# Pacing the Pool engine's indirect row gathers with a small scratch memset in the gather loop, plus the SBUF buffer it writes

A Trainium2 kernel in raw Bass, reviewed for correctness before it was run.

## The reference

~~~python
import numpy as np
import jax
import jax.numpy as jnp
def _softmax(x, axis=-1):
    return jax.nn.softmax(x, axis=axis)
def _gelu(x):
    return jax.nn.gelu(x, approximate=True)
def _silu(x):
    return jax.nn.silu(x)
def _sigmoid(x):
    return jax.nn.sigmoid(x)
def _layernorm(x, axis=-1, eps=1e-05):
    m = jnp.mean(x, axis=axis, keepdims=True)
    v = jnp.var(x, axis=axis, keepdims=True)
    return (x - m) / jnp.sqrt(v + eps)
def _scatter_add(tgt, idx, src, axis=0):
    return tgt.at[idx].add(src)
def _segment_sum(src, seg, n):
    return jax.ops.segment_sum(src, seg, n)
kernel_name = 'mk_audio_tower_d2_tok_audfeat512_r4_1dc763'
def setup_inputs(seed: int=0):
    np.random.seed(seed)
    _w = jnp.asarray
    def _rec_inputs():
        import jax
        import jax.numpy as jnp
        _rk = jax.random.key(seed)
        x = -0.0003702 + 0.999946 * jax.random.normal(jax.random.fold_in(_rk, 1), (64, 256, 64), jnp.float32)
        return x
    x = _rec_inputs()
    def _L0_tok_setup():
        import jax, jax.numpy as jnp
        import numpy as np
        CONTEXT_LEN = 3
        SUBSAMPLING = 3
        key = jax.random.key(seed)
        k1, k2, k3 = jax.random.split(key, 3)
        B, T, D = (32, 500, 64)
        OUT = 128
        x = jax.random.normal(k1, (B, T, D), dtype=jnp.float32)
        weight = jax.random.normal(k2, (OUT, D * CONTEXT_LEN), dtype=jnp.float32)
        weight = weight * (1.0 / np.sqrt(D * CONTEXT_LEN * OUT).astype(np.float32))
        bias = jax.random.normal(k3, (1, OUT), dtype=jnp.float32)
        return {'x': x, 'weight': weight, 'bias': bias}
    _L0_tok_all = _L0_tok_setup()
    _L0_tok_in = {k: v for k, v in _L0_tok_all.items() if k in ('weight', 'bias')}
    del _L0_tok_all
    def _L0_attn_setup():
        import jax, jax.numpy as jnp
        import numpy as np
        import math
        D_MODEL = 128
        key = jax.random.key(seed)
        k1, k2, k3 = jax.random.split(key, 3)
        X = jax.random.normal(k1, (4, 2048, D_MODEL), dtype=jnp.float32)
        s = 1.0 / math.sqrt(D_MODEL)
        W_v = jax.random.uniform(k2, (D_MODEL, D_MODEL), dtype=jnp.float32, minval=-s, maxval=s)
        W_theta = jax.random.uniform(k3, (D_MODEL, D_MODEL), dtype=jnp.float32, minval=-s, maxval=s)
        return {'X': X, 'W_v': W_v, 'W_theta': W_theta}
    _L0_attn_all = _L0_attn_setup()
    _L0_attn_in = {k: v for k, v in _L0_attn_all.items() if k in ('W_v', 'W_theta')}
    del _L0_attn_all
    def _L0_ffn_setup():
        import jax, jax.numpy as jnp
        import numpy as np
        import math
        D_MODEL = 128
        N_EXPERTS = 128
        TOP_K = 8
        N_HEADS = 8
        D_KEYS = 128
        HALF = D_KEYS // 2
        N_BATCH, T_SEQ = (2, 512)
        key = jax.random.key(seed)
        k1, k2, k3, k4, k5, k6 = jax.random.split(key, 6)
        queries = jax.random.normal(k1, (N_BATCH, T_SEQ, D_MODEL), dtype=jnp.float32)
        bound_q = 1.0 / math.sqrt(D_MODEL)
        Wq = jax.random.uniform(k2, (N_HEADS * D_KEYS, D_MODEL), minval=-bound_q, maxval=bound_q, dtype=jnp.float32)
        bq = jax.random.uniform(k3, (N_HEADS * D_KEYS,), minval=-bound_q, maxval=bound_q, dtype=jnp.float32)
        bound_k = 1.0 / math.sqrt(HALF)
        keys = jax.random.uniform(k4, (N_HEADS, 2, N_EXPERTS, HALF), minval=-bound_k, maxval=bound_k, dtype=jnp.float32)
        std = D_MODEL ** (-0.5)
        w_down_embed = std * jax.random.normal(k5, (N_EXPERTS * N_EXPERTS, D_MODEL), dtype=jnp.float32)
        w_up_embed = std * jax.random.normal(k6, (N_EXPERTS * N_EXPERTS, D_MODEL), dtype=jnp.float32)
        return {'queries': queries, 'Wq': Wq, 'bq': bq, 'keys': keys, 'w_down_embed': w_down_embed, 'w_up_embed': w_up_embed}
    _L0_ffn_all = _L0_ffn_setup()
    _L0_ffn_in = {k: v for k, v in _L0_ffn_all.items() if k in ('Wq', 'bq', 'keys', 'w_down_embed', 'w_up_embed')}
    del _L0_ffn_all
    def _L1_attn_setup():
        import jax, jax.numpy as jnp
        import numpy as np
        EPS = 0.001
        HEADS = 8
        DIM_HEAD = 64
        def _causal_linear_attn_bucket1(q, k, v):
            d = q.shape[-1]
            q = jax.nn.softmax(q, axis=-1) * d ** (-0.5)
            k = jnp.exp(k)
            k_cumsum = jnp.cumsum(k, axis=2)
            context = jnp.cumsum(k[..., :, None] * v[..., None, :], axis=2)
            D_inv = 1.0 / jnp.clip(jnp.einsum('bhnd,bhnd->bhn', k_cumsum, q), EPS, None)
            attn = jnp.einsum('bhnd,bhnde,bhn->bhne', q, context, D_inv)
            return attn
        key = jax.random.key(seed)
        ks = jax.random.split(key, 6)
        b, t, qd = (2, 512, 128)
        inner = HEADS * DIM_HEAD
        x = jax.random.normal(ks[0], (b, t, qd), dtype=jnp.float32)
        scale = 0.02
        Wq = scale * jax.random.normal(ks[1], (qd, inner), dtype=jnp.float32)
        Wk = scale * jax.random.normal(ks[2], (qd, inner), dtype=jnp.float32)
        Wv = scale * jax.random.normal(ks[3], (qd, inner), dtype=jnp.float32)
        Wo = scale * jax.random.normal(ks[4], (inner, qd), dtype=jnp.float32)
        bo = jnp.zeros((qd,), dtype=jnp.float32)
        return {'x': x, 'Wq': Wq, 'Wk': Wk, 'Wv': Wv, 'Wo': Wo, 'bo': bo}
    _L1_attn_all = _L1_attn_setup()
    _L1_attn_in = {k: v for k, v in _L1_attn_all.items() if k in ('Wq', 'Wk', 'Wv', 'Wo', 'bo')}
    del _L1_attn_all
    def _L1_ffn_setup():
        import jax, jax.numpy as jnp
        import numpy as np
        B, S, D = (32, 128, 128)
        E, H, O, K = (8, 512, 128, 2)
        key = jax.random.key(seed)
        ks = jax.random.split(key, 5)
        sc = lambda k, shape, scale: jax.random.normal(k, shape, jnp.float32) * scale
        return {'x': sc(ks[0], (B, S, D), 1.0), 'attn_w': sc(ks[1], (D, 1), 0.05), 'attn_b': jnp.zeros((1,), jnp.float32), 'gate_w': sc(ks[2], (D, E), 0.05), 'gate_b': jnp.zeros((E,), jnp.float32), 'w1': sc(ks[3], (E, D, H), 0.02), 'b1': jnp.zeros((E, H), jnp.float32), 'w2': sc(ks[4], (E, H, O), 0.02), 'b2': jnp.zeros((E, O), jnp.float32)}
    _L1_ffn_all = _L1_ffn_setup()
    _L1_ffn_in = {k: v for k, v in _L1_ffn_all.items() if k in ('attn_w', 'attn_b', 'gate_w', 'gate_b', 'w1', 'b1', 'w2', 'b2')}
    del _L1_ffn_all
    return {'x': x, 'L0_tok_weight': _L0_tok_in['weight'], 'L0_tok_bias': _L0_tok_in['bias'], 'L0_attn_W_v': _L0_attn_in['W_v'], 'L0_attn_W_theta': _L0_attn_in['W_theta'], 'L0_ffn_Wq': _L0_ffn_in['Wq'], 'L0_ffn_bq': _L0_ffn_in['bq'], 'L0_ffn_keys': _L0_ffn_in['keys'], 'L0_ffn_w_down_embed': _L0_ffn_in['w_down_embed'], 'L0_ffn_w_up_embed': _L0_ffn_in['w_up_embed'], 'L1_attn_Wq': _L1_attn_in['Wq'], 'L1_attn_Wk': _L1_attn_in['Wk'], 'L1_attn_Wv': _L1_attn_in['Wv'], 'L1_attn_Wo': _L1_attn_in['Wo'], 'L1_attn_bo': _L1_attn_in['bo'], 'L1_ffn_attn_w': _L1_ffn_in['attn_w'], 'L1_ffn_attn_b': _L1_ffn_in['attn_b'], 'L1_ffn_gate_w': _L1_ffn_in['gate_w'], 'L1_ffn_gate_b': _L1_ffn_in['gate_b'], 'L1_ffn_w1': _L1_ffn_in['w1'], 'L1_ffn_b1': _L1_ffn_in['b1'], 'L1_ffn_w2': _L1_ffn_in['w2'], 'L1_ffn_b2': _L1_ffn_in['b2']}
def reference(x, L0_tok_weight, L0_tok_bias, L0_attn_W_v, L0_attn_W_theta, L0_ffn_Wq, L0_ffn_bq, L0_ffn_keys, L0_ffn_w_down_embed, L0_ffn_w_up_embed, L1_attn_Wq, L1_attn_Wk, L1_attn_Wv, L1_attn_Wo, L1_attn_bo, L1_ffn_attn_w, L1_ffn_attn_b, L1_ffn_gate_w, L1_ffn_gate_b, L1_ffn_w1, L1_ffn_b1, L1_ffn_w2, L1_ffn_b2):
    import jax
    import jax.numpy as jnp
    def _L0_tok_ref(x, weight, bias):
        import jax, jax.numpy as jnp
        import numpy as np
        CONTEXT_LEN = 3
        SUBSAMPLING = 3
        B, T, D = x.shape
        l = CONTEXT_LEN
        N = T - l + 1
        spliced = jnp.concatenate([x[:, i:i + N, :] for i in range(l)], axis=-1)
        spliced = spliced[:, ::SUBSAMPLING, :]
        return jnp.einsum('bnk,ok->bno', spliced, weight) + bias[0]
    def _L0_attn_ref(X, W_v, W_theta):
        import jax, jax.numpy as jnp
        import numpy as np
        import math
        D_MODEL = 128
        n = X.shape[1]
        d = X.shape[2]
        XW_v = X @ W_v.T
        theta_X = X @ W_theta.T
        first_term = jnp.mean(XW_v, axis=1, keepdims=True)
        kv = jnp.einsum('bnd,bne->bde', theta_X, XW_v)
        second_term = X @ kv / (n * math.sqrt(d))
        return first_term + second_term
    def _L0_ffn_ref(queries, Wq, bq, keys, w_down_embed, w_up_embed):
        import jax, jax.numpy as jnp
        import numpy as np
        import math
        D_MODEL = 128
        N_EXPERTS = 128
        TOP_K = 8
        N_HEADS = 8
        D_KEYS = 128
        HALF = D_KEYS // 2
        N_BATCH, T_SEQ = (2, 512)
        N, T, D = queries.shape
        H, E, K = (N_HEADS, N_EXPERTS, TOP_K)
        q_tok = queries.reshape(-1, D)
        qh = q_tok @ Wq.T + bq
        qh = qh.reshape(-1, H, 2, HALF)
        sub_scores = jnp.einsum('nhcf,hcef->nhce', qh, keys)
        s, idx = jax.lax.top_k(sub_scores, K)
        all_scores = (s[:, :, 0, :, None] + s[:, :, 1, None, :]).reshape(-1, H, K * K)
        all_idx = (idx[:, :, 0, :, None] * E + idx[:, :, 1, None, :]).reshape(-1, H, K * K)
        best_s, best_pos = jax.lax.top_k(all_scores, K)
        indices = jnp.take_along_axis(all_idx, best_pos, axis=-1)
        w_down = w_down_embed[indices]
        w_up = w_up_embed[indices]
        x = jnp.einsum('nd,nhkd->nhk', q_tok, w_down)
        x = jax.nn.gelu(x)
        vals = x * jax.nn.softmax(best_s, axis=-1)
        out = jnp.einsum('nhk,nhkd->nd', vals, w_up)
        return out.reshape(N, T, D)
    def _L1_attn_ref(x, Wq, Wk, Wv, Wo, bo):
        import jax, jax.numpy as jnp
        import numpy as np
        EPS = 0.001
        HEADS = 8
        DIM_HEAD = 64
        def _causal_linear_attn_bucket1(q, k, v):
            d = q.shape[-1]
            q = jax.nn.softmax(q, axis=-1) * d ** (-0.5)
            k = jnp.exp(k)
            k_cumsum = jnp.cumsum(k, axis=2)
            context = jnp.cumsum(k[..., :, None] * v[..., None, :], axis=2)
            D_inv = 1.0 / jnp.clip(jnp.einsum('bhnd,bhnd->bhn', k_cumsum, q), EPS, None)
            attn = jnp.einsum('bhnd,bhnde,bhn->bhne', q, context, D_inv)
            return attn
        b, t, _ = x.shape
        q = x @ Wq
        k = x @ Wk
        v = x @ Wv
        split = lambda z: z.reshape(b, t, HEADS, DIM_HEAD).transpose(0, 2, 1, 3)
        q, k, v = (split(q), split(k), split(v))
        attn = _causal_linear_attn_bucket1(q, k, v)
        attn = attn.transpose(0, 2, 1, 3).reshape(b, t, HEADS * DIM_HEAD)
        return attn @ Wo + bo
    def _L1_ffn_ref(x, attn_w, attn_b, gate_w, gate_b, w1, b1, w2, b2):
        import jax, jax.numpy as jnp
        import numpy as np
        B, S, D = (32, 128, 128)
        E, H, O, K = (8, 512, 128, 2)
        scores = x @ attn_w + attn_b
        aw = jax.nn.softmax(scores, axis=1)
        pooled = jnp.sum(x * aw, axis=1)
        gates = jax.nn.softmax(pooled @ gate_w + gate_b, axis=-1)
        _, idx = jax.lax.top_k(gates, K)
        mask = jnp.sum(jax.nn.one_hot(idx, E, dtype=gates.dtype), axis=-2)
        g = gates * mask
        g = g / (jnp.sum(g, axis=-1, keepdims=True) + 1e-09)
        h = jax.nn.gelu(jnp.einsum('bsd,edh->ebsh', x, w1) + b1[:, None, None, :], approximate=False)
        eo = jax.nn.gelu(jnp.einsum('ebsh,eho->ebso', h, w2) + b2[:, None, None, :], approximate=False)
        return jnp.einsum('ebso,be->bso', eo, g)
    h = _L0_tok_ref(x, L0_tok_weight, L0_tok_bias)
    h = h + _L0_attn_ref(_layernorm(h, axis=-1), L0_attn_W_v, L0_attn_W_theta)
    h = h + _L0_ffn_ref(_layernorm(h, axis=-1), L0_ffn_Wq, L0_ffn_bq, L0_ffn_keys, L0_ffn_w_down_embed, L0_ffn_w_up_embed)
    h = h + _L1_attn_ref(_layernorm(h, axis=-1), L1_attn_Wq, L1_attn_Wk, L1_attn_Wv, L1_attn_Wo, L1_attn_bo)
    h = h + _L1_ffn_ref(_layernorm(h, axis=-1), L1_ffn_attn_w, L1_ffn_attn_b, L1_ffn_gate_w, L1_ffn_gate_b, L1_ffn_w1, L1_ffn_b1, L1_ffn_w2, L1_ffn_b2)
    return h
_drawn_inputs = setup_inputs
def setup_inputs(seed=0):
    import zlib
    import numpy as np
    out = dict(_drawn_inputs(seed))
    spreads = {'L1_attn_bo': (0.0, 0.1),
     'L1_ffn_gate_b': (0.0, 0.8),
     'L1_ffn_b1': (0.0, 0.8),
     'L1_ffn_b2': (0.0, 0.278)}
    factors = {'L0_ffn_bq': 3.468,
     'L1_attn_Wq': 8.0,
     'L1_attn_Wk': 8.0,
     'L1_ffn_attn_w': 8.0,
     'L1_ffn_gate_w': 3.295,
     'L1_ffn_w1': 3.634,
     'L1_ffn_w2': 3.327}
    for name, (base, spread) in spreads.items():
        noise = np.random.default_rng([zlib.crc32(name.encode()), seed]).standard_normal(out[name].shape)
        drawn = base * np.exp(spread * noise) if base else spread * noise
        out[name] = jnp.asarray(drawn.astype(out[name].dtype))
    for name, factor in factors.items():
        out[name] = (out[name] * factor).astype(out[name].dtype)
    return out
~~~

## The kernel before

This version passed the check below.

Parts that the change does not touch are left out, as marked.

~~~python
from collections import namedtuple
from contextlib import ExitStack
import concourse.bass as bass
from concourse import mybir
F32 = mybir.dt.float32
BF16 = mybir.dt.bfloat16
I32 = mybir.dt.int32
U32 = mybir.dt.uint32
ALU = mybir.AluOpType
ACT = mybir.ActivationFunctionType
AX = mybir.AxisListType
B, FRAMES, FEAT = 64, 256, 64
CTX = 3
N = 85
D = 128
KIN = CTX * FEAT // 2
HEADS, EXP, TOPK = 8, 128, 8
ROW = 2 * D
LH, LD = 8, 64
E, HID = 8, 512
HB = HID // D
LN_EPS = 1e-5
CLIP = 1e-3
DEN_EPS = 1e-9
NB = 3
GROUPS = B // NB
REST = B - GROUPS * NB
GT = NB * N
TURNS = GROUPS // 4
HALF = EXP // 2
CH = 4
NCH = HALF // CH
ROUND = 8
UNITS = 4
UR = HEADS * TOPK // UNITS
SCALED = UR - 4
QSUM = 384
MAGIC = 0x5F3759DF
NEWTON = 3
EO = 2
USES = 3 * E
def tower(nc, xg, xl, tok_w, tok_b, wv_t, wth_t, pq_w, pq_b, pkeys, table, aq, ak, av, ao, abo,
          pool_w, pool_b, gate_w, gate_b, w1, b1, w2, b2, out, out_last):
    ctx = ExitStack()
    with ctx:
        def sb(name, shape, dt=F32):
            return ctx.enter_context(nc.sbuf_tensor(name, shape, dt))
        def bank(name):
            return ctx.enter_context(nc.psum_tensor(name, [128, 512], F32))
        def sem(name):
            return ctx.enter_context(nc.semaphore(name))
        tok_ws = sb("tok_ws", [KIN, 2, D])
        wv_s = sb("wv_s", [D, D])
        wth_s = sb("wth_s", [D, D])
        ck = sb("ck", [D, 2 * HEADS * EXP])
        aq_s = sb("aq_s", [D, LH * LD])
        ak_s = sb("ak_s", [D, LH * LD])
        av_s = sb("av_s", [D, LH * LD])
        ao_s = sb("ao_s", [D, HB, D])
        pool_ws = sb("pool_ws", [D, 1])
        pool_bs = sb("pool_bs", [1, 1])
        gate_ws = sb("gate_ws", [D, E])
        gate_bs = sb("gate_bs", [1, E])
        w1_b = sb("w1_b", [D, 2, HID])
        w2_b = sb("w2_b", [D, 2, HB, D])
        b1_s = sb("b1_s", [D, E, HB])
        b2_s = sb("b2_s", [D, E])
        ident = sb("ident", [128, 128])
        ones = sb("ones", [128, 128])
        mean_col = sb("mean_col", [N, 1])
        causal = sb("causal", [N, N])
        iota8 = sb("iota8", [128, 8])
        halves = sb("halves", [D, 2])
        own_batch = sb("own_batch", [NB, NB, E])
        h0 = sb("h0", [N, NB, D])
        gv = sb("gv", [D, NB, D])
        z0 = gv[0:N, :, :]
        mixed = sb("mixed", [D, NB * D + GT])
        gram = mixed[:, 0:NB * D].rearrange("p (b d) -> p b d", b=NB)
        z0t = mixed[:, NB * D:NB * D + GT].rearrange("p (b n) -> p b n", b=NB)
        x_s = mixed[0:KIN, 0:2 * GT].rearrange("p (c n) -> p c n", c=2)
        zmean = sb("zmean", [D, NB])
        kv = gram
        h1 = h0
        st0 = sb("st0", [N, NB, 6])
        mv0 = sb("mv0", [N, NB, 2])
        nw0 = sb("nw0", [N, 4, NB])
        h1p = sb("h1p", [128, 2, D])
        hres = sb("hres", [128, 4, D])
        q_s = sb("q_s", [128, D])
        qt_s = sb("qt_s", [D, 128])
        st1 = sb("st1", [128, 6])
        mv1 = sb("mv1", [128, 2])
        nw1 = sb("nw1", [128, 5, 1])
        sc = sb("sc", [128, 2 * HEADS, EXP])
        s8 = sb("s8", [128, 2 * HEADS, TOPK])
        i8 = sb("i8", [128, 2 * HEADS, TOPK], U32)
        i8f = sb("i8f", [128, 2 * HEADS, TOPK])
        pair = sc[:, 0:4, :].rearrange("p a (b c) -> p (a b) c", c=64).rearrange("p h (k l) -> p h k l", k=TOPK)
        best = sb("best", [128, HEADS, TOPK])
        pos = sb("pos", [128, HEADS, TOPK], U32)
        found = sb("found", [128, 4, HEADS * TOPK])
        ab = found[:, 0:2, :].bitcast(U32)
        hit = sc[:, 4:12, :].rearrange("p a (b c) -> p (a b) c", c=64).rearrange("p h (k l) -> p h k l", k=TOPK)
        iab = found[:, 2:4, :]
        idx = sb("idx", [128, 3, HEADS * TOPK], U32)
        es = s8[:, 0:HEADS, :]
        den = sb("den", [128, 2, HEADS])
        smh = sb("smh", [128, 3, HEADS * TOPK])
        ring = sb("ring", [128, UNITS, UR, ROW])
        spare = ring[0:1, 2:4, :, :].rearrange("p u k d -> p (u k d)")
        cb = spare[:, 0:2048]
        cbr = spare[:, 2048:4096]
        cbp = spare[:, 4096:7168].bitcast(BF16).rearrange("p (a n) -> p a n", a=3)
        xu = sb("xu", [128, UR])
        th = sb("th", [128, UR])
        vu = sb("vu", [128, UNITS, UR])
        h2p = sb("h2p", [128, 2, D])
        h2 = sb("h2", [N, NB, D])
        h2d = sb("h2d", [N, NB, D])
        st2 = sb("st2", [N, NB, 6])
        mv2 = sb("mv2", [N, NB, 2])
        nw2 = sb("nw2", [N, 4, NB])
        z2 = sb("z2", [N, NB, D])
        z2t = sb("z2t", [D, GT])
        kt = sb("kt", [D, HB, GT])
        mx = sb("mx", [N, NB, LH])
        qe_all = sb("qe_all", [128, NB, LH, LD])
        qe = qe_all[0:N, :, :, :]
        below = qe_all[96:99, :, :, :].rearrange("p b h d -> p (b h d)")
        cb3 = below[:, 0:HEADS * EXP].bitcast(BF16)
        ones3 = below[:, 1280:1280 + 64].bitcast(BF16)
        tok_bs = below[0:1, 1024:1024 + D]
        abo_s = below[0:1, 1152:1152 + D]
        vx = sb("vx", [N, NB, LH, LD + 1])
        qt = sb("qt", [D, NB, HB, N])
        sm = sb("sm", [N, 2, HB, N])
        dn = sb("dn", [N, NB, 3, LH])
        at_s = qe
        att = qt
        z3 = z2
        z3t = sb("z3t", [D, NB, N])
        row = sb("row", [1, NB * D])
        rmean = row[:].rearrange("p (b d) -> p b d", b=NB)
        pw = row[:, 0:NB * N].rearrange("p (b n) -> p b n", b=NB)
        pmx = sb("pmx", [1, 2, NB])
        pz = z2t[:].rearrange("p (b n) -> p b n", b=NB)
        pooled = sb("pooled", [D, NB])
        gl = sb("gl", [NB, 6, E])
        g1 = sb("g1", [NB, 4])
        gi = sb("gi", [NB, E], U32)
        gd = sb("gd", [NB, NB, E])
        gb = sb("gb", [D, NB, E])
        ht = sb("ht", [D, 3, 2, GT])
        eo = sb("eo", [D, EO, NB, N])
        h3t = sb("h3t", [D, NB, N])
        acc = sb("acc", [D, NB, N])
        gs = sb("gs", [128, HALF, 128])
        tb = sb("tb", [128, 4, CH, D])
        hot1 = sb("hot1", [128, 2, ROUND // 2, EXP])
        hot2 = sb("hot2", [128, 2, ROUND // 2, 2, HALF])
        pick = sb("pick", [128, 3, HEADS * TOPK])
        cols = sb("cols", [128, 2, 64])
        own = sb("own", [128, 2, 64])
        qd = sb("qd", [D, 128])
        wk = gs[:].rearrange("p i n -> p (i n)")[:, 0:(E - 2) * 2 * HID].rearrange("p (e h) -> p e h", e=E - 2)
        turned = nc.dram_tensor("turned", [2 * NCH * D, CH * EXP], F32, kind="Internal").ap()
        A = [bank("bank_s0"), bank("bank_s1")]
        U = bank("bank_u")
        Q = bank("bank_q")
        G = [bank("bank_l0"), bank("bank_l1")]
        X = [bank("bank_x0"), bank("bank_x1")]
        qrep = Q[:, 0:3 * D].rearrange("p (j d) -> p j d", j=3)
        iota = Q[:, 3 * D:4 * D]
        qtp = A[0][:, 0:128]
        tokens_loaded = sem("tokens_loaded")
        loaded = sem("loaded")
        late_loaded = sem("late_loaded")
        split_moved = sem("split_moved")
        consts = sem("consts")
        pool_order = sem("pool_order")
        setup_ps = sem("setup_ps")
        setup_ck = sem("setup_ck")
        setup_cb = sem("setup_cb")
        setup_dve = sem("setup_dve")
        x_in = sem("x_in")
        a_tok = sem("a_tok")
        a_h0 = sem("a_h0")
        a_dve = sem("a_dve")
        a_z0 = sem("a_z0")
        a_gram_ps = sem("a_gram_ps")
        a_gram = sem("a_gram")
        a_gv_ps = sem("a_gv_ps")
        a_gv = sem("a_gv")
        a_kv_ps = sem("a_kv_ps")
        a_kv = sem("a_kv")
        a_out_ps = sem("a_out_ps")
        a_h1 = sem("a_h1")
        packed = sem("packed")
        q_dve = sem("q_dve")
        t_dve = sem("t_dve")
        t_q = sem("t_q")
        t_qt_ps = sem("t_qt_ps")
        t_qt = sem("t_qt")
        t_qrep = sem("t_qrep")
        t_kept = sem("t_kept")
        t_sc_ps = sem("t_sc_ps")
        t_sc = sem("t_sc")
        t_idx = sem("t_idx")
        t_es = sem("t_es")
        t_ee = sem("t_ee")
        gathered = [sem(f"gathered{u}") for u in range(UNITS)]
        u_arg = sem("u_arg")
        u_th = sem("u_th")
        u_v = sem("u_v")
        u_up = sem("u_up")
        u_first = sem("u_first")
        u_fused = sem("u_fused")
        u_sum = sem("u_sum")
        t_red = sem("t_red")
        t_h2 = sem("t_h2")
        unpacked = [sem(f"unpacked{j}") for j in range(2)]
        unpacked_d = sem("unpacked_d")
        rows_in = [sem(f"rows_in{c}") for c in range(8)]
        rows_ps = sem("rows_ps")
        rows_out = sem("rows_out")
        rows_kept = [sem(f"rows_kept{c}") for c in range(8)]
        d_pick = sem("d_pick")
        d_tab = [sem(f"d_tab{c}") for c in range(4)]
        d_used = sem("d_used")
        d_ps = sem("d_ps")
        d_act = sem("d_act")
        d_eq = sem("d_eq")
        d_hot = sem("d_hot")
        d_dve = sem("d_dve")
        w_in = [sem(f"w_in{e}") for e in range(2)]
        w_kept = [sem(f"w_kept{e}") for e in range(2, E)]
        l_dve = sem("l_dve")
        l_z2 = sem("l_z2")
        l_z2t_ps = sem("l_z2t_ps")
        l_z2t = sem("l_z2t")
        l_q_ps = sem("l_q_ps")
        l_qs = sem("l_qs")
        l_qe = sem("l_qe")
        l_k_ps = sem("l_k_ps")
        l_k = sem("l_k")
        l_v_ps = sem("l_v_ps")
        l_v = sem("l_v")
        l_qt_ps = sem("l_qt_ps")
        l_qt = sem("l_qt")
        l_s_ps = sem("l_s_ps")
        l_s = sem("l_s")
        l_a_ps = sem("l_a_ps")
        l_a = sem("l_a")
        l_at_ps = sem("l_at_ps")
        l_at = sem("l_at")
        l_o_ps = sem("l_o_ps")
        l_h3 = sem("l_h3")
        l_z3 = sem("l_z3")
        l_z3t_ps = sem("l_z3t_ps")
        l_z3t = sem("l_z3t")
        l_h3t = sem("l_h3t")
        r_sc_ps = sem("r_sc_ps")
        r_sub = sem("r_sub")
        r_exp = sem("r_exp")
        r_aw = sem("r_aw")
        r_aw_ps = sem("r_aw_ps")
        r_pool = sem("r_pool")
        r_gate_ps = sem("r_gate_ps")
        r_gsub = sem("r_gsub")
        r_gexp = sem("r_gexp")
        r_dve = sem("r_dve")
        r_gd = sem("r_gd")
        r_gb_ps = sem("r_gb_ps")
        r_gb = sem("r_gb")
        x_ps = sem("x_ps")
        x_out = sem("x_out")
        m_acc = sem("m_acc")
        stored = sem("stored")
        carried = sem("carried")
        EARLY = 5 * 16
        LATE = 12 * 16
        NCONST = 12
        def expert_uses():
            uses = []
            for e in range(E):
                uses += [("hidden", e, 0)] + ([("out", e - 1, 0)] if e else []) + [("hidden", e, 1)]
            return uses + [("out", E - 1, 0)]
        uses = expert_uses()
        assert len(uses) == USES
        place = {use: i for i, use in enumerate(uses)}
        def uses_between(lo, hi):
            return list(enumerate(uses))[place["hidden", lo, 0] if lo < E else USES:place["hidden", hi, 0] if hi < E else USES]
        def first(v):
            return isinstance(v, int) and v <= 0
        def batches(g):
            return 0 if first(g) else g * NB - (NB - REST)
        def moves(g):
            return 0 if first(g) else g * 64 - 48
        class Chain:
            def __init__(self, eng, s, turn, per, short=None):
                short = per if short is None else short
                self.eng, self.s, self.n = eng, s, 0
                self.per = short if first(turn) else per
                self.base = 0 if first(turn) else turn * per - (per - short)
            def did(self, ins):
                ins.then_inc(self.s, 1)
                self.n += 1
            def wait(self, back=0):
# ... lines 310 to 476 left out
                    down_rows(0, c)
            def keep_weights():
                sp.wait_ge(d_used, TURNS * 4 * NCH)
                for e in range(2, E):
                    sp.dma_start(wk[:, e - 2, 0:HID], w1[:, e * HID:e * HID + HID]).then_inc(w_kept[e - 2], 16)
                    sp.dma_start(wk[:, e - 2, HID:2 * HID], w2[:, e * HID:e * HID + HID]).then_inc(w_kept[e - 2], 16)
            r, n = steps["R", 0], steps["N", 0]
            d_0, e_0, f_0, g_0 = steps["D", 0], steps["E", 0], steps["F", 0], steps["G", 0]
            d_1, e_1, f_1, g_1 = steps["D", 1], steps["E", 1], steps["F", 1], steps["G", 1]
            d_2, e_2, f_2, g_2 = steps["D", 2], steps["E", 2], steps["F", 2], steps["G", 2]
            d_3, e_3, f_3, g_3 = steps["D", 3], steps["E", 3], steps["F", 3], steps["G", 3]
            d_4, e_4, f_4, g_4 = steps["D", 4], steps["E", 4], steps["F", 4], steps["G", 4]
            one, two, three = steps["1", TURNS], steps["2", TURNS], steps["3", TURNS]
            late_loads()
            load(r)
            more_table_rows(8, 24)
            load(n)
            more_table_rows(24, 26)
            pack_rows(r)
            more_table_rows(26, 32)
            first_down_rows()
            unpack_first(n)
            load_ahead(n)
            pack_rows(n)
            load(e_0)
            pack_rows(d_0)
            unpack_second(n)
            unpack_first(d_0)
            store_out(d_0)
            unpack_first(e_0)
            load(f_0)
            pack_rows(e_0)
            feed(0, 0, 0, 8)
            unpack_second(e_0)
            feed(0, 0, 8, 12)
            store_out(e_0)
            feed(0, 0, 12, 16)
            unpack_first(f_0)
            load(g_0)
            pack_rows(f_0)
            unpack_second(f_0)
            feed(0, 1, 0, 16)
            unpack_first(g_0)
            unpack_dense(d_1)
            load_ahead(g_0)
            pack_rows(g_0)
            load(e_1)
            store_out(g_0)
            pack_rows(d_1)
            unpack_second(g_0)
            unpack_first(d_1)
            store_out(d_1)
            unpack_first(e_1)
            load(f_1)
            pack_rows(e_1)
            feed(1, 0, 0, 12)
            unpack_second(e_1)
            feed(1, 0, 12, 15)
            store_out(e_1)
            feed(1, 0, 15, 16)
            unpack_first(f_1)
            load(g_1)
            pack_rows(f_1)
            store_out(f_1)
            unpack_second(f_1)
            unpack_first(g_1)
            load_ahead(g_1)
            pack_rows(g_1)
            load(e_2)
            store_out(g_1)
            feed(1, 1, 0, 3)
            unpack_second(g_1)
            feed(1, 1, 3, 16)
            unpack_dense(d_2)
            pack_rows(d_2)
            unpack_first(d_2)
            store_out(d_2)
            unpack_first(e_2)
            load(f_2)
            pack_rows(e_2)
            feed(2, 0, 0, 9)
            store_out(e_2)
            feed(2, 0, 9, 16)
            unpack_second(e_2)
            unpack_first(f_2)
            load(g_2)
            pack_rows(f_2)
            unpack_second(f_2)
            store_out(f_2)
            unpack_first(g_2)
            load_ahead(g_2)
            pack_rows(g_2)
            feed(2, 1, 0, 2)
            load(e_3)
            feed(2, 1, 2, 5)
            unpack_second(g_2)
            feed(2, 1, 5, 8)
            store_out(g_2)
            feed(2, 1, 8, 16)
            unpack_dense(d_3)
            pack_rows(d_3)
            unpack_first(d_3)
            unpack_first(e_3)
            store_out(d_3)
            load(f_3)
            pack_rows(e_3)
            feed(3, 0, 0, 11)
            store_out(e_3)
            feed(3, 0, 11, 15)
            unpack_second(e_3)
            feed(3, 0, 15, 16)
            unpack_first(f_3)
            load(g_3)
            pack_rows(f_3)
            store_out(f_3)
            unpack_second(f_3)
            unpack_first(g_3)
            load_ahead(g_3)
            pack_rows(g_3)
            load(e_4)
            feed(3, 1, 0, 4)
            unpack_second(g_3)
            feed(3, 1, 4, 5)
            store_out(g_3)
            feed(3, 1, 5, 16)
            unpack_dense(d_4)
            pack_rows(d_4)
            unpack_first(d_4)
            unpack_first(e_4)
            store_out(d_4)
            load(f_4)
            pack_rows(e_4)
            feed(4, 0, 0, 6)
            store_out(e_4)
            feed(4, 0, 6, 9)
            unpack_second(e_4)
            feed(4, 0, 9, 12)
            unpack_first(f_4)
            feed(4, 0, 12, 16)
            pack_rows(f_4)
            unpack_second(f_4)
            store_out(f_4)
            unpack_first(g_4)
            feed(4, 1, 0, 14)
            store_out(g_4)
            feed(4, 1, 14, 16)
            unpack_second(g_4)
            unpack_dense(one)
            unpack_first(one)
            keep_weights()
            store_out(one)
            store_out(two)
            store_out(three)
            sp.wait_ge(stored, (GROUPS + 1) * 16)
        @block.gpsimd
        def _(pool):
            pool.memset(ident[:], 0.0).then_inc(pool_order, 1)
            pool.memset(ones[:], 1.0).then_inc(consts, 1)
            pool.memset(mean_col[:], 1.0 / N).then_inc(consts, 1)
            pool.memset(causal[:], 1.0).then_inc(pool_order, 1)
            pool.memset(own_batch[:], 1.0).then_inc(pool_order, 1)
            pool.wait_ge(pool_order, 3)
            pool.affine_select(out=ident[:], in_=ident[:], compare_op=ALU.not_equal, fill=1.0, base=0,
                               pattern=[[-1, 128]], channel_multiplier=1).then_inc(consts, 1)
            pool.affine_select(out=causal[:], in_=causal[:], compare_op=ALU.is_ge, fill=0.0, base=0,
                               pattern=[[1, N]], channel_multiplier=-1).then_inc(consts, 1)
            pool.affine_select(out=own_batch[:], in_=own_batch[:], compare_op=ALU.is_equal, fill=0.0, base=0,
                               pattern=[[1, NB], [0, E]], channel_multiplier=-1).then_inc(consts, 1)
            pool.iota(iota8[:], pattern=[[1, 8]], base=0, channel_multiplier=0,
                      allow_small_or_imprecise_dtypes=True).then_inc(consts, 1)
            pool.memset(vx[:, :, :, LD:LD + 1], 1.0).then_inc(consts, 1)
            pool.memset(h1p[:], 0.0).then_inc(consts, 1)
            pool.memset(halves[:], 0.0).then_inc(pool_order, 1)
            pool.wait_ge(pool_order, 4)
            pool.iota(hot1[:, 0, 0, :], pattern=[[1, EXP]], base=0, channel_multiplier=0,
                      allow_small_or_imprecise_dtypes=True).then_inc(pool_order, 1)
            pool.wait_ge(pool_order, 5)
            pool.memset(halves[0:LD, 0:1], 1.0).then_inc(consts, 1)
            pool.memset(halves[LD:D, 1:2], 1.0).then_inc(consts, 1)
            def gather(t, turn, j, rows, first):
                pool.wait_ge(t_idx, turn + 1)
                for u in range(UNITS):
                    if not first:
                        pool.wait_ge(u_sum, (t - 1) * UNITS + (u + 1))
                    pool.sem_inc(carried)
                    for k in range(UR):
                        c = u * UR + k
                        pool.indirect_dma_start(
                            ring[0:rows, u, k, :], None, table,
                            bass.IndirectOffsetOnAxis(ap=idx[0:rows, j, c:c + 1], axis=0)).then_inc(gathered[u], 16)
            gather(0, 0, 2, N, True)
            gather(1, 1, 0, 128, False)
            gather(2, 2, 1, 128, False)
            for R in range(TURNS):
                gather(R * 7 + 3, R * 8 + 3, 2, 128, False)
                gather(R * 7 + 4, R * 8 + 4, 0, 128, False)
                gather(R * 7 + 5, R * 8 + 6, 1, 128, False)
                gather(R * 7 + 6, R * 8 + 7, 0, 128, False)
                gather(R * 7 + 7, R * 8 + 8, 1, 128, False)
                gather(R * 7 + 8, R * 8 + 9, 0, 128, False)
                gather(R * 7 + 9, R * 8 + 10, 1, 128, False)
        @block.tensor
        def _(pe):
            mm = pe.matmul
            def a_tokens(g, nb, ahead=False):
                pe.wait_ge(x_in, g * 16 + 16)
                if ahead:
                    pe.wait_ge(t_sc, g * 8 - 8)
                elif not first(g):
                    pe.wait_ge(t_sc, g * 8 - 4)
                for b in range(nb):
                    o = A[0][0:N, b * D:b * D + D]
                    mm(o, x_s[:, 0, b * N:b * N + N], tok_ws[:, 0, :], start=True, stop=False)
                    mm(o, x_s[:, 1, b * N:b * N + N], tok_ws[:, 1, :], start=False, stop=False)
                    ins = mm(o, ones[96:97, 0:N], tok_bs, start=False, stop=True)
                ins.then_inc(a_tok, 1)
            def a_gram_of(g, nb):
                pe.wait_ge(a_z0, g + 1)
                for b in range(nb):
                    mm(A[0][:, b * D:b * D + D], z0[:, b, :], z0[:, b, :], start=True, stop=True)
                for b in range(nb):
                    mm(A[1][:, NB * N + b:NB * N + b + 1], z0[:, b, :], mean_col[:], start=True, stop=True)
                for b in range(nb):
                    ins = pe.transpose(A[1][:, b * N:b * N + N], z0[:, b, :], ident[0:N, 0:N])
                ins.then_inc(a_gram_ps, 1)
            def a_values(g, nb):
                pe.wait_ge(a_gram, g + 1)
                for b in range(nb):
                    mm(A[0][:, b * D:b * D + D], gram[:, b, :], wv_s[:], start=True, stop=True)
                for b in range(nb):
                    ins = mm(A[1][0:1, b * D:b * D + D], zmean[:, b:b + 1], wv_s[:], start=True, stop=True)
                ins.then_inc(a_gv_ps, 1)
            def a_kv_of(g, nb):
                pe.wait_ge(a_gv, g + 1)
                mm(A[0][:, 0:nb * D], wth_s[:], gv[:, 0:nb, :].rearrange("p b d -> p (b d)"), start=True, stop=True).then_inc(a_kv_ps, 1)
            def a_out(g, nb):
                pe.wait_ge(a_kv, g + 1)
                for b in range(nb):
                    o = A[1][0:N, b * D:b * D + D]
                    mm(o, z0t[:, b, :], kv[:, b, :], start=True, stop=False)
                    ins = mm(o, ones[0:1, 0:N], rmean[:, b, :], start=False, stop=True)
                ins.then_inc(a_out_ps, 1)
            def t_turn(t, rows):
                pe.wait_ge(t_q, t + 1)
                pe.transpose(qtp[:, 0:rows], q_s[0:rows, :], ident[0:rows, 0:rows]).then_inc(t_qt_ps, 1)
            def t_scores(t, rows):
                for c in range(4):
                    t_scores1(t, rows, c)
            def t_scores1(t, rows, c, dense=False, qt=None):
                if c == 0 and dense:
                    pe.wait_ge(t_sc, t * 4 - 1)
                elif c == 0:
                    pe.wait_ge(t_qt, (t if qt is None else qt) + 1)
                elif c == 1 and dense:
                    pe.wait_ge(t_sc, t * 4)
                if c >= 2:
                    pe.wait_ge(t_sc, t * 4 + (c - 1))
                cols = slice(c * 512, c * 512 + 512)
                mm(A[c % 2][0:rows, :], qd[:] if dense else qt_s[:, 0:rows], ck[:, cols], start=True, stop=False)
                mm(A[c % 2][0:rows, :], ones3[:, 0:rows], cb3[:, cols], start=False, stop=True).then_inc(t_sc_ps, 1)
            def unit_sum(t, u, rows):
                pe.wait_ge(u_up, t * UNITS + (u + 1))
                if u == 0 and not first(t):
                    pe.wait_ge(t_red, t)
                pe.wait_ge(u_fused, t * UNITS + (u + 1))
                for c in range(SCALED // 4):
                    ins = mm(U[0:rows, :], ident[0:rows, 0:rows], ring[0:rows, u, 4 * c:4 * c + 4, D:ROW],
                             start=(u == 0 and c == 0), stop=(u == UNITS - 1 and c == SCALED // 4 - 1))
                ins.then_inc(u_sum, 1)
            def l_turn(g, nb):
                pe.wait_ge(l_z2, g + 1)
                if not first(g):
                    pe.wait_ge(r_gb, g)
                for b in range(nb):
                    ins = pe.transpose(G[0][:, b * N:b * N + N], z2[:, b, :], ident[0:N, 0:N])
                ins.then_inc(l_z2t_ps, 1)
            def l_queries(g, nb, bs):
                for b in bs:
                    if b == 0:
                        pe.wait_ge(l_z2t, g + 1)
                    if b == 2:
                        pe.wait_ge(l_qs, batches(g) + 1)
                    if b < nb:
                        mm(G[(b + 1) % 2][0:N, :], z2t[:, b * N:b * N + N], aq_s[:], start=True, stop=True).then_inc(l_q_ps, 1)
            def l_keys(g, nb, half):
                n = nb * N
                if nb == NB or half == 1:
                    pe.wait_ge(l_qs, batches(g) + (2 + half if nb == NB else 1))
                for m in range(2):
                    w = ak_s[:, (2 * half + m) * D:(2 * half + m + 1) * D]
                    ins = mm(G[half][:, m * n:m * n + n], w, z2t[:, 0:n], start=True, stop=True)
                ins.then_inc(l_k_ps, 1)
            def l_values(g, nb, b):
                if True:
                    if b < 2:
                        pe.wait_ge(l_k, g * 2 + (b + 1))
                    else:
                        pe.wait_ge(l_v, batches(g) + 1)
                    mm(G[b % 2][0:N, :], z2t[:, b * N:b * N + N], av_s[:], start=True, stop=True).then_inc(l_v_ps, 1)
            def l_queries_turn(g, nb, b):
                if True:
                    if b == 0:
                        pe.wait_ge(l_v, batches(g) + 2) if nb == NB else pe.wait_ge(l_k, g * 2 + 2)
                    elif b == 1:
                        pe.wait_ge(l_v, batches(g) + 3)
                    else:
                        pe.wait_ge(l_qt, batches(g) + 1)
                    pe.wait_ge(l_qe, batches(g) + (b + 1))
                    for m in range(HB):
                        ins = pe.transpose(G[(b + 1) % 2][:, m * N:m * N + N],
                                           qe[:, b, 2 * m:2 * m + 2, :].rearrange("p a d -> p (a d)"), ident[0:N, 0:N])
                    ins.then_inc(l_qt_ps, 1)
            def l_scores(g, nb, b):
                for odd in range(2):
                    if b:
                        pe.wait_ge(l_a, 2 * batches(g) + (2 * b - 1 + odd))
                    elif nb == NB:
                        pe.wait_ge(l_qt, batches(g) + (2 + odd))
                    else:
                        pe.wait_ge(l_v, batches(g) + 1)
                        pe.wait_ge(l_qt, batches(g) + 1)
                    if b:
                        pe.wait_ge(l_qt, batches(g) + (b + 1))
                    elif not odd:
                        pe.wait_ge(l_qt, batches(g) + nb)
                        for bb in range(nb):
                            for m in range(HB):
                                mm(G[0][0:N, QSUM + bb * LH + 2 * m:QSUM + bb * LH + 2 * m + 2], qt[:, bb, m, :], halves[:],
                                   start=True, stop=True)
                    r = slice(odd * LD, odd * LD + LD)
                    for m in range(HB):
                        ins = mm(G[odd][0:N, m * N:m * N + N], kt[r, m, b * N:b * N + N], qt[r, b, m, :],
                                 start=True, stop=True)
                    ins.then_inc(l_s_ps, 1)
            def l_weighted(g, nb, b):
                for odd in range(2):
                    pe.wait_ge(l_s, 2 * batches(g) + (2 * b + 1 + odd))
                    for m in range(HB):
                        ins = mm(G[odd][0:N, m * (LD + 1):(m + 1) * (LD + 1)], sm[:, odd, m, :], vx[:, b, 2 * m + odd, :],
                                 start=True, stop=True)
                    ins.then_inc(l_a_ps, 1)
            def l_out(g, nb, b):
                if True:
                    if b < 2:
                        pe.wait_ge(l_a, 2 * batches(g) + (2 * nb - 1 + (b if nb == NB else 1)))
                    else:
                        pe.wait_ge(l_at, batches(g) + 1)
                    for m in range(HB):
                        ins = pe.transpose(G[b % 2][:, m * N:m * N + N],
                                           at_s[:, b, 2 * m:2 * m + 2, :].rearrange("p a d -> p (a d)"), ident[0:N, 0:N])
                    ins.then_inc(l_at_ps, 1)
            def l_out2(g, nb):
                for b in range(nb):
                    pe.wait_ge(l_at, batches(g) + (max(b, 1) + 1 if nb == NB else 1))
                    o = G[1][0:N, b * D:b * D + D]
                    for m in range(HB):
                        mm(o, att[:, b, m, :], ao_s[:, m, :], start=(m == 0), stop=False)
                    ins = mm(o, ones[96:97, 0:N], abo_s, start=False, stop=True)
                ins.then_inc(l_o_ps, 1)
            def l_turn_out(g, nb, src):
                pe.wait_ge(l_z3, g + 1)
                for b in range(nb):
                    pe.transpose(G[0][:, b * N:b * N + N], z3[:, b, :], ident[0:N, 0:N])
                for b in range(nb):
                    ins = pe.transpose(G[1][:, b * N:b * N + N], src[:, b, :], ident[0:N, 0:N])
                ins.then_inc(l_z3t_ps, 1)
            def route0(g, nb):
                n = nb * N
                pe.wait_ge(l_z3t, g + 1)
                mm(G[0][0:1, 0:n], pool_ws[:], z3t[:, 0:nb, :].rearrange("p b n -> p (b n)"), start=True, stop=True).then_inc(r_sc_ps, 1)
            def route1(g, nb):
                n = nb * N
                pe.wait_ge(l_h3t, g + 1)
                pe.wait_ge(r_aw, g + 1)
                mm(G[1][:, 0:n], ones[0:1, :], pw[:, 0:nb, :].rearrange("p b n -> p (b n)"), start=True, stop=True).then_inc(r_aw_ps, 1)
            def route2(g, nb):
                pe.wait_ge(r_pool, g + 1)
                mm(G[0][0:nb, 256:256 + E], pooled[:, 0:nb], gate_ws[:], start=True, stop=False)
                mm(G[0][0:nb, 256:256 + E], ones[0:1, 0:nb], gate_bs[:], start=False, stop=True).then_inc(r_gate_ps, 1)
            def spread_gates(g, nb):
                pe.wait_ge(r_gd, g + 1)
# ... lines 858 to 4994 left out
        A_SHORT, L_SHORT = 14, 39
        A_STEPS, Q_STEPS, T_STEPS, L_STEPS, R_STEPS = 18, 12, 64, 55, 13
# ... lines 4997 to 7278 left out
def kernel(**inputs):
# ... lines 7280 to 7314 left out
    for name, v in data.items():
        v = _np.ascontiguousarray(v)
        arrays[f"in_{name}_dram"] = v
        args.append(nc.dram_tensor(f"in_{name}_dram", v.shape, _mybir.dt.from_np(v.dtype), kind="ExternalInput").ap())
    outs = []
    for i, shape in enumerate([(GROUPS * D, GT), (D, REST * N)]):
        outs.append(nc.dram_tensor(f"out_{i}_dram", shape, F32, kind="ExternalOutput").ap())
# ... lines 7322 to 7327 left out
~~~

## The change

The Pool queue issues 64 indirect gathers per tile back to back to fill the four units of `ring`. The change puts a short Pool memset after each gather, so that the gathers are spaced out and DMAs from other queues find room between them. The memset writes a new 48-column scratch buffer, `spacer`, which nothing reads. The gathers, their semaphores and their waits stay as they were.

~~~diff
--- before.py
+++ after.py
@@ -115,8 +115,9 @@
         xu = sb("xu", [128, UR])
         th = sb("th", [128, UR])
         vu = sb("vu", [128, UNITS, UR])
         h2p = sb("h2p", [128, 2, D])
+        spacer = sb("spacer", [128, 48])
         h2 = sb("h2", [N, NB, D])
         h2d = sb("h2d", [N, NB, D])
         st2 = sb("st2", [N, NB, 6])
         mv2 = sb("mv2", [N, NB, 2])
@@ -663,8 +664,9 @@
                         c = u * UR + k
                         pool.indirect_dma_start(
                             ring[0:rows, u, k, :], None, table,
                             bass.IndirectOffsetOnAxis(ap=idx[0:rows, j, c:c + 1], axis=0)).then_inc(gathered[u], 16)
+                        pool.memset(spacer[:], 0.0)
             gather(0, 0, 2, N, True)
             gather(1, 1, 0, 128, False)
             gather(2, 2, 1, 128, False)
             for R in range(TURNS):
~~~

## The check

The check is the build for the chip, then a run in the instruction-level simulator with its race detector on. The run must end, and the outputs must be finite and agree with the reference within bounds. The ways it can end:

A. it passes
B. a data race: two accesses to the same memory (SBUF, PSUM or DRAM) that nothing orders, a PSUM bank conflict among them
C. a semaphore race: a wait that different increments can meet, or an increment or clear that is not ordered with a wait and can change what the wait sees
D. deadlock or hang: instructions wait on each other for ever, whether the build finds the cycle, the simulator stops, or the run times out
E. NaN or inf turns up in an output or on the way
F. wrong values: finite, but they differ from the reference by more than the check allows
G. a read of memory that was never written or still holds another tile's data, or an access out of bounds
H. the build refuses the kernel: no space, an operand or instruction that the hardware rules do not allow, or a check of the builder such as low-precision accumulation
I. the chip stops the program with an error

## The review, before the run

**`spacer`: writers, readers and order (least trusted).** The only writer is `pool.memset(spacer[:], 0.0)` and there is no reader. It runs once per gather: UNITS × UR = 4 × 16 = 64 times per `gather` call. TURNS = (64 // 3) // 4 = 5, so there are 3 + 7 × 5 = 38 calls and 2432 memsets. All of them write the same 192 bytes on all 128 partitions.

The memset carries no `then_inc`, and no wait stands between one memset and the next. The waits in the loop, `pool.wait_ge(t_idx, turn + 1)` and `pool.wait_ge(u_sum, ...)`, depend on VectorE index work and on the PE sums behind `gathered[u]`. None of them can show that a memset has completed, because a memset publishes nothing. `pool.sem_inc(carried)` is not attached to the memset either. Only issue order relates memset k to memset k+1.

The rest of the kernel does not rely on Pool issue order. The setup writes `halves` three times. It guards the second write with `pool.memset(halves[:], 0.0).then_inc(pool_order, 1)` and `pool.wait_ge(pool_order, 4)` before `pool.memset(halves[0:LD, 0:1], 1.0)`. That is the same pattern, Pool write over Pool write, with an explicit completion wait. The `Chain` class, with its `did` and `wait`, keeps the same kind of own-engine count.

The Trainium skill's GPSIMD Engine Reference says that a Pool instruction's completion gates only what waits on its semaphore and does not hold back the next Pool instruction. On the chip the overlap is harmless: each Q7 core owns the same 16 partitions every time, and every write stores zero. A detector that asks for a completion edge would still report write after write at the second memset. A detector that accepts program order for overwrites on one engine would pass it. The visible code does not settle which rule applies.

**SBUF space.** The `sb` tensors of the old version add up to 212,200 bytes per partition, or about 212,608 if each is rounded up to 32 bytes. The largest are `ring` at 65,536, `gs` at 32,768, and `ck`, `sc` and `tb` at 8,192 each. About 208 KiB is usable, which leaves a few hundred bytes. `spacer` takes 192, so it should fit, by a small margin. Small builder constants outside this list could use some of that, so a refusal is possible but not likely.

**Gather semaphores.** `gathered[u]` still gets 16 increments of 16 per unit and tile. The new instruction touches no semaphore, so no wait count moves. Safe.

**`ring` reuse.** The overwrite of unit u still waits for `u_sum` at `(t - 1) * UNITS + (u + 1)` before its first gather. The memset comes after that wait and writes elsewhere. Safe.

**`idx` lifetime.** A slower Pool queue reads `idx` later. Consumers of the gathered rows wait on `gathered[u]`, not on time, and the order that protects `idx` is unchanged by the delay. Safe as far as shown.

**Deadlock.** The memset waits for nothing and adds no edge. Gathers only finish later. Safe.

**Operand rules.** This is an fp32 memset into SBUF, 128 partitions, start aligned, on an engine that may write SBUF. Safe.

**Layout shift.** Tensors allocated after `h2p` may move by 192 bytes. The views (`below`, `spare`, `wk`) derive from their own tensors, so none depends on an absolute address. Safe.

**Numerics and uninitialised reads.** No value on the path to the output changes, and `spacer` is never read. Safe.

**Chances.** A 0.41, B 0.48, C 0.02, D 0.02, E 0.005, F 0.01, G 0.005, H 0.045, I 0.005.

Forecast: B.

## The result

The version failed with a data race.

~~~text
RaceCondition: Single-core race (core 0)
WRITE(spacer) without proper synchronization with prior op WRITE(spacer) which is Pool instruction #22, but this WRITE is only synchronized with Pool instructions through #20.
Prior Instruction I-866 :  PL Memset out=[dt.float32@spacer_set:[[48, 128], [1, 48]]] mode=Const constant=0 
Current Instruction I-870 :  PL Memset out=[dt.float32@spacer_set:[[48, 128], [1, 48]]] mode=Const constant=0 
~~~

## The repair

A later version passed the same check. Against the failing version:

~~~diff
--- before.py
+++ after.py
@@ -28,18 +28,19 @@
 GT = NB * N
 TURNS = GROUPS // 4
 HALF = EXP // 2
 CH = 4
 NCH = HALF // CH
 ROUND = 8
 UNITS = 4
 UR = HEADS * TOPK // UNITS
 SCALED = UR - 4
+SPACE = 300
 QSUM = 384
 MAGIC = 0x5F3759DF
 NEWTON = 3
 EO = 2
 USES = 3 * E
 def tower(nc, xg, xl, tok_w, tok_b, wv_t, wth_t, pq_w, pq_b, pkeys, table, aq, ak, av, ao, abo,
           pool_w, pool_b, gate_w, gate_b, w1, b1, w2, b2, out, out_last):
     ctx = ExitStack()
     with ctx:
@@ -110,19 +111,18 @@
         ring = sb("ring", [128, UNITS, UR, ROW])
         spare = ring[0:1, 2:4, :, :].rearrange("p u k d -> p (u k d)")
         cb = spare[:, 0:2048]
         cbr = spare[:, 2048:4096]
         cbp = spare[:, 4096:7168].bitcast(BF16).rearrange("p (a n) -> p a n", a=3)
         xu = sb("xu", [128, UR])
         th = sb("th", [128, UR])
         vu = sb("vu", [128, UNITS, UR])
         h2p = sb("h2p", [128, 2, D])
-        spacer = sb("spacer", [128, 48])
         h2 = sb("h2", [N, NB, D])
         h2d = sb("h2d", [N, NB, D])
         st2 = sb("st2", [N, NB, 6])
         mv2 = sb("mv2", [N, NB, 2])
         nw2 = sb("nw2", [N, 4, NB])
         z2 = sb("z2", [N, NB, D])
         z2t = sb("z2t", [D, GT])
         kt = sb("kt", [D, HB, GT])
         mx = sb("mx", [N, NB, LH])
@@ -659,19 +659,19 @@
                 for u in range(UNITS):
                     if not first:
                         pool.wait_ge(u_sum, (t - 1) * UNITS + (u + 1))
                     pool.sem_inc(carried)
                     for k in range(UR):
                         c = u * UR + k
                         pool.indirect_dma_start(
                             ring[0:rows, u, k, :], None, table,
                             bass.IndirectOffsetOnAxis(ap=idx[0:rows, j, c:c + 1], axis=0)).then_inc(gathered[u], 16)
-                        pool.memset(spacer[:], 0.0)
+                        pool.nop(cycle_cnt=SPACE)
             gather(0, 0, 2, N, True)
             gather(1, 1, 0, 128, False)
             gather(2, 2, 1, 128, False)
             for R in range(TURNS):
                 gather(R * 7 + 3, R * 8 + 3, 2, 128, False)
                 gather(R * 7 + 4, R * 8 + 4, 0, 128, False)
                 gather(R * 7 + 5, R * 8 + 6, 1, 128, False)
                 gather(R * 7 + 6, R * 8 + 7, 0, 128, False)
                 gather(R * 7 + 7, R * 8 + 8, 1, 128, False)
~~~

## Which parts matter

Each of these was run through the same check:

- only the part of the repair at lines 37 to 37 (from `QSUM = 384`) of the failing version: failed with a data race, as before
- the repair without its part at lines 119 to 119 (from `spacer = sb("spacer", [128, 48])`) of the failing version: passed the check

## Why

**The fault.** The failing version adds `spacer = sb("spacer", [128, 48])` and, inside the innermost loop of `gather`, `pool.memset(spacer[:], 0.0)`. Every trip writes the same 192 bytes on all 128 partitions. The memset has no `then_inc`, so no wait in this loop can show that it has finished, and the next memset waits for nothing that implies it. Only issue order in the Pool queue relates the two, and the race detector does not count that as synchronization.

The message says this directly. Prior and current instruction are both `PL Memset` on `spacer_set`, with the same access pattern. The prior one is `Pool instruction #22`, and the current one `is only synchronized with Pool instructions through #20`.

A count of the Pool program fits the first two trips:

1. Count each Pool call as one instruction, from 1, waits and `sem_inc` included. Setup runs from `pool.memset(ident[:], 0.0)` to `pool.memset(halves[LD:D, 1:2], 1.0)`, which is #1 to #18.
2. In `gather(0, 0, 2, N, True)`, `pool.wait_ge(t_idx, turn + 1)` is #19. `first` is true, so the `u_sum` wait is skipped, and `pool.sem_inc(carried)` is #20.
3. The first `indirect_dma_start` is #21 and the first memset is #22.
4. The memset of the trip k = 1 is then the current instruction.

This numbering is an assumption that agrees with the message; the tool does not state its convention. Why the known order stops at exactly #20, and what lies between the names I-866 and I-870, is not settled.

The gather between the two memsets does not order them. It writes `ring`, and its increment goes to `gathered[u]`, on which this loop does not wait. Within a unit there are 16 memsets with no wait at all between them.

**The repair.** Its effective change is `pool.nop(cycle_cnt=SPACE)` in place of the memset. A nop with a cycle count names no operand, so no second write exists to be ordered. This is a cure and not a silencing: the unordered accesses are gone.

`SPACE = 300` is needed only because the nop uses the name. Run alone, it failed with the same race. Removing the `spacer` tensor has nothing to do with the result: the repair with the allocation kept passed. That run also shows that the extra buffer fits in SBUF, so space was never the problem.

**What is not settled.** The check tests correctness, so it does not show whether the nop spaces the gathers as the memset would have, or whether either helps speed. The Trainium skill's Advanced Engine Details page says a NOP counts sequencer cycles, and gives the POOL sequencer 1.2 GHz at the default power profile. By that, 300 cycles are about 250 ns.

Keeping the memset and ordering it by a dedicated semaphore, with an increment on each memset and a wait before the next, should also supply the missing edge. That is not run. The message reports only one pair, so whether memsets of different units or different `gather` calls are also unordered is not shown.

## On a chip

On the chip this fault should do no harm; only the checker objects. The Trainium skill's GPSIMD Engine Reference says that consecutive Pool instructions are no barrier between the Q7 cores but that each core serves its own 16 partitions of every instruction, and the code writes the same zeros to the same partitions each time and never reads `spacer`. No chip run is shown.

## The review in hindsight

The review forecast B and named the exact pair of accesses. The deciding step was "The memset carries no `then_inc`, and no wait stands between one memset and the next", followed by the check that the `t_idx` and `u_sum` waits cannot show a memset complete.

The comparison with `halves` supported it. There the kernel overwrites Pool output from Pool and puts `pool.wait_ge(pool_order, 4)` between the two writes. The review still wrote that "The visible code does not settle which rule applies" and left A at 0.41. The code alone could not prove the detector's rule, but an explicit completion wait for a write over a write on one engine was strong evidence of it, and deserved more weight.

Its SBUF total, which left only a small margin, agrees with the run that kept the allocation and passed. Its view that the overlap is harmless on the chip also stands, and it rightly did not let that decide what the detector would report.

## What to carry to other kernels

A scratch write added only to pass time is still a memory access, and for this race detector repeated writes to the same bytes of one buffer from one Pool queue need a completion wait or an explicit drain between them, even when nothing reads the buffer and every value is the same. When a change puts such an instruction in a loop, ask what orders trip k with trip k+1; a DMA between them does not by itself. If only a delay is wanted, an instruction without an operand, such as a nop with a cycle count, leaves nothing to race.
